# A change to a kernel

A Trainium2 kernel in raw Bass. Each change is traced through the code before it is run; then its result is given, and at the end why.

## The inputs

From the reference program:

~~~python
kernel_name = 'mk_metaformer_d1_conv_nchw128_r2_7d71d3'
_drawn_inputs = setup_inputs
def setup_inputs(seed: int=0):
    np.random.seed(seed)
    _w = jnp.asarray
    def _rec_inputs():
        import jax
        import jax.numpy as jnp
        _gk = jax.random.key(seed)
        x = 7.22e-05 + 1 * jax.random.normal(jax.random.fold_in(_gk, 1), (16, 64, 32, 32), jnp.float32)
        return x
    x = _rec_inputs()
    def _L0_conv_setup():
        import jax, jax.numpy as jnp
        import numpy as np
        from jax import lax
        def _conv2d_nchw(x, w, pad_h):
            return lax.conv_general_dilated(x, w, window_strides=(1, 1), padding=((pad_h, pad_h), (0, 0)), dimension_numbers=('NCHW', 'OIHW', 'NCHW'))
        key = jax.random.key(seed)
        ks = jax.random.split(key, 7)
        B, C, S, W = (16, 64, 32, 32)
        NH = 64
        return {'image': jax.random.normal(ks[0], (B, C, S, W), dtype=jnp.float32), 'w_itos': jax.random.normal(ks[1], (4 * NH, C, 3, 1), dtype=jnp.float32) * 0.05, 'b_itos': jax.random.normal(ks[2], (4 * NH,), dtype=jnp.float32) * 0.05, 'w_stos': jax.random.normal(ks[3], (4 * NH, NH, 3, 1), dtype=jnp.float32) * 0.05, 'b_stos': jax.random.normal(ks[4], (4 * NH,), dtype=jnp.float32) * 0.05, 'h0': jax.random.normal(ks[5], (NH, W, 1), dtype=jnp.float32), 'c0': jax.random.normal(ks[6], (NH, W, 1), dtype=jnp.float32)}
    _L0_conv_all = _L0_conv_setup()
    _L0_conv_in = {k: v for k, v in _L0_conv_all.items() if k in ('w_itos', 'b_itos', 'w_stos', 'b_stos', 'h0', 'c0')}
    del _L0_conv_all
    def _L0_ffn_setup():
        import jax, jax.numpy as jnp
        import numpy as np
        B, S, D, E, H, O, K = (256, 1024, 64, 32, 256, 64, 8)
        key = jax.random.key(seed)
        k0, k1, k2, k3 = jax.random.split(key, 4)
        x = jax.random.normal(k0, (B, S, D), dtype=jnp.float32)
        gate_w = jax.random.normal(k1, (E, D), dtype=jnp.float32) * (1.0 / np.sqrt(D))
        gate_b = jnp.zeros((E,), dtype=jnp.float32)
        weight1 = jax.random.uniform(k2, (E, D + 1, H), dtype=jnp.float32, minval=-1.0, maxval=1.0) * (1.0 / np.sqrt(D + 1))
        weight2 = jax.random.uniform(k3, (E, H + 1, O), dtype=jnp.float32, minval=-1.0, maxval=1.0) * (1.0 / np.sqrt(H + 1))
        return {'x': x, 'gate_w': gate_w, 'gate_b': gate_b, 'weight1': weight1, 'weight2': weight2}
    _L0_ffn_all = _L0_ffn_setup()
    _L0_ffn_in = {k: v for k, v in _L0_ffn_all.items() if k in ('gate_w', 'gate_b', 'weight1', 'weight2')}
    del _L0_ffn_all
    return {'x': x, 'L0_conv_w_itos': _L0_conv_in['w_itos'], 'L0_conv_b_itos': _L0_conv_in['b_itos'], 'L0_conv_w_stos': _L0_conv_in['w_stos'], 'L0_conv_b_stos': _L0_conv_in['b_stos'], 'L0_conv_h0': _L0_conv_in['h0'], 'L0_conv_c0': _L0_conv_in['c0'], 'L0_ffn_gate_w': _L0_ffn_in['gate_w'], 'L0_ffn_gate_b': _L0_ffn_in['gate_b'], 'L0_ffn_weight1': _L0_ffn_in['weight1'], 'L0_ffn_weight2': _L0_ffn_in['weight2']}
def setup_inputs(seed=0):
    import zlib
    import numpy as np
    out = dict(_drawn_inputs(seed))
    spreads = {'L0_ffn_gate_b': (0.0, 0.1)}
    factors = {'L0_conv_b_stos': 3.137,
     'L0_ffn_gate_w': 8.0,
     'L0_ffn_weight1': 8.0,
     'L0_ffn_weight2': 8.0}
    for name, (base, spread) in spreads.items():
        noise = np.random.default_rng([zlib.crc32(name.encode()), seed]).standard_normal(out[name].shape)
        drawn = base * np.exp(spread * noise) if base else spread * noise
        out[name] = jnp.asarray(drawn.astype(out[name].dtype))
    for name, factor in factors.items():
        out[name] = (out[name] * factor).astype(out[name].dtype)
    return out
~~~

## The kernel

This version passes the check below. Parts that the changes do not touch are left out, as marked.

~~~python
from contextlib import ExitStack
import concourse.bass as bass
from concourse import mybir
F32 = mybir.dt.float32
F16 = mybir.dt.float16
ACT = mybir.ActivationFunctionType
ALU = mybir.AluOpType
AX = mybir.AxisListType
B, C, S, W = 16, 64, 32, 32
E, K, H = 32, 8, 256
NB = B // 2
COLS = NB * W
RT = 4
TOK = RT * W
NT = S // RT
NG = NB // 2
QUAD = 4
GATES = 4 * C
GATE_ORDER = (3, 2, 0, 1)
PAD = W + 2
W_STACKS = ((0, 0, 0), (0, 1, 1), (1, 0, 0), (1, 1, 1), (1, 2, 2), (0, 0, 1), (1, 0, 1))
X_PARTS, H_PARTS, X_PAIR, H_PAIR = (0, 1), (2, 3, 4), 5, 6
EPS_CONV, EPS_FFN = 1e-6, 1e-5
DMA = 16
BN = 6
X_LOADS = ((0, 1), (1, 2), (2, 4), (4, 8))
AHEAD = 3
class Tile:
    def __init__(self, n, half, par):
        self.n, self.half, self.par = n, half, par
    def shift(self, d):
        p = self.par + d
        return Tile(self.n + d, self.half + p // 2, p % 2)
def known(v):
    return isinstance(v, int)
def wait(eng, sem, value):
    if not known(value) or value > 0:
        eng.wait_ge(sem, value)
def metaformer(nc, x, w_itos, b_itos, w_stos, b_stos, h0, c0, gate_w, gate_b, w1, w2, out, scratch0, scratch1):
    ctx = ExitStack()
    with ctx:
        def sb(name, shape, dt=F32):
            return ctx.enter_context(nc.sbuf_tensor(name, shape, dt))
        def sem(name):
            return ctx.enter_context(nc.semaphore(name))
# ... lines 46 to 114 left out
        psum = [ctx.enter_context(nc.psum_tensor(f"ps{i}", [128, 512], F32)) for i in range(8)]
# ... lines 116 to 118 left out
        PICK_BANKS = psum[4:6] + psum[0:2]
        HID_BANKS = psum[0:2] + psum[4:6]
        HT_BANKS = psum[2:4] + psum[6:8]
        Y_BANKS = psum[4:8]
# ... lines 123 to 146 left out
        s_r0t = sem("s_r0t")
        s_r0c = sem("s_r0c")
        s_scr0 = sem("s_scr0")
        s_rb = sem("s_rb")
# ... lines 151 to 174 left out
        s_r1 = sem("s_r1")
        s_rfs = sem("s_rfs")
        s_r1t = sem("s_r1t")
# ... lines 178 to 183 left out
        s_sub = sem("s_sub")
        s_exp = sem("s_exp")
        s_tope = sem("s_tope")
        s_unp = sem("s_unp")
        s_pick = sem("s_pick")
        s_pt = sem("s_pt")
        s_ptm = sem("s_ptm")
        s_pool = sem("s_pool")
        s_pe = sem("s_pe")
        s_po = sem("s_po")
        s_pot = sem("s_pot")
        s_hid = sem("s_hid")
        s_gelu = sem("s_gelu")
        s_ht = sem("s_ht")
        s_hte = sem("s_hte")
        s_o = sem("s_o")
        s_oe = sem("s_oe")
        s_ot = sem("s_ot")
        s_ob = sem("s_ob")
        s_y = sem("s_y")
        s_ye = sem("s_ye")
        s_out = [sem(f"s_out{p}") for p in range(2)]
        x_cm = x.rearrange("(a b) c s w -> a c b (s w)", a=2)
        out_cm = out.rearrange("(a b) c s w -> a c b (s w)", a=2)
        NSTK = 6
        def half(h):
            return slice(C * h, C * h + C)
        def hi_rows(h):
            return slice(C * h, C * h + C)
        def lo_rows(h):
            return slice(C * (1 - h), C * (1 - h) + C)
        block = ctx.enter_context(nc.Block())
        @block.sync
        def _(q):
            def load_x_in(t):
                q.wait_ge(s_p0t, 2 * t.n)
                for h in range(2):
                    q.dma_start(x_in[half(h), :, :], x_cm[h, :, :, bass.ds(t.n * TOK, TOK)]).then_inc(s_xin, DMA)
            def store_r0(t):
                q.wait_ge(s_r0c, t.n)
                q.dma_start(scratch0[t.par], r0t[:, t.par, :]).then_inc(s_scr0, DMA)
            def spread_r0(t):
                q.wait_ge(s_scr0, DMA * t.n)
                for h in range(2):
                    q.dma_start(rb[half(h), :, :], scratch0[t.par].rearrange("(b h) t -> h b t", h=2)[h]
                                .partition_broadcast(C)).then_inc(s_rb, DMA)
            def stack_x(t):
                for h in range(2):
                    q.wait_ge(s_xhi, 2 * t.n + h + 1)
                    hi = x_parts[t.par][h][hi_rows(h), :, :]
                    pair, below = x_pair[t.par][h], x_pair[1 - t.par][h]
                    q.dma_start(pair[0:C, 1:RT, :], hi[:, 0:RT - 1, :]).then_inc(s_stk, DMA)
                    q.dma_start(pair[C:2 * C, :, :], hi).then_inc(s_stk, DMA)
                    q.dma_start(below[0:C, 0:1, :], hi[:, RT - 1:RT, :]).then_inc(s_stk, DMA)
            def spread_r1(t):
                q.wait_ge(s_r1c, t.n + 1)
                q.dma_start(scratch1[:, :], r1t[:, :]).then_inc(s_scr1, DMA)
                q.wait_ge(s_scr1, DMA * (t.n + 1))
                r_g = scratch1.rearrange("(g q) t -> q g t", q=QUAD)
                for k in range(QUAD):
                    q.dma_start(rbf[E * k:E * k + E, :, :], r_g[k].partition_broadcast(E)).then_inc(s_rbf, DMA)
            def keep_x1(t):
                q.wait_ge(s_x1, RT * (t.n + 1))
                q.dma_start(xc[:, :, bass.ds(t.n, 1), :], x1t[:, t.par, :, :].unsqueeze(2)).then_inc(s_x1f, DMA)
            def phase(t, first=False, left=AHEAD):
                if not first and left >= AHEAD:
                    load_x_in(t.shift(AHEAD))
                if not first:
                    keep_x1(t.shift(-1))
                if left > 0:
                    stack_x(t.shift(1))
                if first:
                    store_r0(t.shift(2))
                if left > 1:
                    spread_r0(t.shift(2))
                if not first:
                    spread_r1(t.shift(-1))
                if left >= AHEAD:
                    store_r0(t.shift(AHEAD))
            t0, t7 = Tile(0, 0, 0), Tile(NT - 1, (NT - 1) // 2, 1)
            def load_x(k):
                a, b = X_LOADS[k]
                for h in range(2):
                    q.dma_start(xc[half(h), :, a:b, :], x_cm[h, :, :, a * TOK:b * TOK]
                                .rearrange("c b (n t) -> c b n t", t=TOK)).then_inc(s_x[k], DMA)
            load_x(0)
            for a in range(2):
                for n, w in enumerate((w_itos, w_stos)):
                    q.dma_start(w_rows[:, a, n, :], w[128 * a:128 * a + 128].rearrange("o c k one -> o (c k one)")) \
                        .then_inc(s_wld, DMA)
            load_x(1)
            for h in range(2):
                q.dma_start(h32[half(h), 1, :].rearrange("p (b w) -> p b w", w=W),
                            h0.rearrange("c w one -> c one w").to_broadcast([C, NB, W])).then_inc(s_init, DMA)
                q.dma_start(cell[half(h), 0, :].rearrange("p (b w) -> p b w", w=W),
                            c0.rearrange("c w one -> c one w").to_broadcast([C, NB, W])).then_inc(s_init, DMA)
            for h in range(2):
                for n, b in enumerate((b_itos, b_stos)):
                    q.dma_start(b_rows[:, n, half(h)], b.rearrange("(g c) -> g c", c=C)).then_inc(s_wld2, DMA)
            load_x(2)
            q.wait_ge(s_zero, 1)
            for h in range(2):
                q.dma_start(gw_rows[E * h:E * h + E, C * h:C * h + C], gate_w).then_inc(s_wld2, DMA)
            for k in range(QUAD):
                q.dma_start(gbias[E * k:E * k + E, :], gate_b.unsqueeze(1)).then_inc(s_wld2, DMA)
            q.dma_start(b2_rows[:, :], w2[:, H, :]).then_inc(s_wld2, DMA)
            stack_x(t0)
            store_r0(t0.shift(1))
            spread_r0(t0.shift(1))
            load_x(3)
            phase(t0, first=True)
            with q.Fori(0, (NT - 4) // 2) as k:
                t = Tile(2 * k + 1, k, 1)
                phase(t)
                phase(t.shift(1))
            for left in (2, 1, 0):
                phase(t7.shift(-left), left=left)
            keep_x1(t7)
            spread_r1(t7)
            q.dma_start(w1s[:, :, :], w1.rearrange("e k h -> k e h")).then_inc(s_w12, DMA)
            for k in range(2):
                q.dma_start(w2s[:, k, :, :], w2[:, 128 * k:128 * k + 128, :].rearrange("e k o -> k e o")) \
                    .then_inc(s_w12, DMA)
            for b in range(NB):
                q.wait_ge(s_ye, 2 * b + 2)
                for h in range(2):
                    q.dma_start(out_cm[h, :, b, :], y[half(h), b % 2, :]).then_inc(s_out[b % 2], DMA)
            for p in range(2):
                q.wait_ge(s_out[p], DMA * NB)
        @block.gpsimd
        def _(p):
            p.memset(gw_rows[:, :], 0.0).then_inc(s_zero, 1)
            p.memset(ident[:, :], 0.0).then_inc(s_const, 1)
            p.wait_ge(s_const, 1)
            p.affine_select(out=ident[:, :], in_=ident[:, :], compare_op=ALU.not_equal, fill=1.0,
                            base=0, pattern=[[-1, 128]], channel_multiplier=1).then_inc(s_const, 1)
            p.memset(pow_exp[:, :], -0.5).then_inc(s_const, 1)
            for par in range(2):
                for h in range(2):
                    p.memset(h_stk[par][h][:, :, :], 0.0).then_inc(s_const, 1)
                    p.memset(h_pair[par][h][:, :, :], 0.0).then_inc(s_const, 1)
            for h in range(2):
                p.memset(x_parts[1][h][:, RT - 1, :], 0.0).then_inc(s_const, 1)
                p.memset(x_pair[0][h][0:C, 0, :], 0.0).then_inc(s_const, 1)
            p.wait_ge(s_const, 15)
            def rsqrt0(t):
                p.wait_ge(s_fin0, 5 * (t.n + 1))
                if known(t.n) and t.n == 2:
                    p.wait_ge(s_xs, 2)
                elif not known(t.n) or t.n > 2:
                    p.wait_ge(s_r0t, t.n - 2)
                p.tensor_tensor(r0[:, t.par, :], v0[:, t.par, 1, :], pow_exp[:, :], ALU.pow).then_inc(s_r0, 1)
            def rsqrt1(t):
                p.wait_ge(s_fin1, 5 * (t.n + 1))
                p.tensor_tensor(r1[:, :], v1[:, 1, :], pow_exp[:, :], ALU.pow).then_inc(s_r1, 1)
            def residual(t, i):
                n = RT * t.n + i
                p.wait_ge(s_h32, n + 1)
                rows = slice(W * i, W * i + W)
                p.tensor_tensor(x1t[:, t.par, :, rows].unsqueeze(2), xc[:, :, bass.ds(t.n, 1), rows],
                                h32[:, i % 2, :].rearrange("p (b w) -> p b w", w=W).unsqueeze(2), ALU.add) \
                    .then_inc(s_x1, 1)
            def scale_logits(t):
                p.wait_ge(s_lgr, t.n + 1)
                p.wait_ge(s_rbf, QUAD * DMA * (t.n + 1))
                p.tensor_tensor(lg[:, :, bass.ds(t.n, 1), :], lgr[:, :, :].unsqueeze(2), rbf[:, :, :].unsqueeze(2),
                                ALU.mult).then_inc(s_lgm, 1)
            def scale_rows(t, before):
                p.wait_ge(s_rb, 2 * DMA * t.n)
                for h in range(2):
                    p.wait_ge(s_xlo[h], t.n)
                p.tensor_tensor(xr[:, :, :, :],
                                xc[:, :, 1:, :][:, :, bass.ds(before, 1), :]
                                .rearrange("p b n (s w) -> p (n s) b w", w=W),
                                rb[:, :, :].rearrange("p b (s w) -> p s b w", w=W), ALU.mult).then_inc(s_xr, 1)
            def lo_of_x(t):
                p.wait_ge(s_xhi, 2 * t.n + 1)
                p.tensor_tensor(x_parts[t.par][0][lo_rows(0), :, :],
                                xr[half(0), :, :, :].rearrange("p s b w -> p s (b w)"),
                                x_parts[t.par][0][hi_rows(0), :, :], ALU.subtract).then_inc(s_xlo[0], 1)
            def phase(t, first=False, left=AHEAD):
                residual(t, 0)
                if left > 0:
                    scale_rows(t.shift(1), t.n)
                residual(t, 1)
                if not first:
                    rsqrt1(t.shift(-1))
                if left > 0:
                    if first:
                        p.wait_ge(s_x1, 2)
                    else:
                        p.wait_ge(s_r1, t.n)
                    lo_of_x(t.shift(1))
                    p.wait_ge(s_xlo[0], t.n + 2)
                residual(t, 2)
                if left >= AHEAD:
                    rsqrt0(t.shift(AHEAD))
                residual(t, 3)
                if not first:
                    p.wait_ge(s_x1f, DMA * t.n)
                    scale_logits(t.shift(-1))
            t0, t7 = Tile(0, 0, 0), Tile(NT - 1, (NT - 1) // 2, 1)
            rsqrt0(t0)
            rsqrt0(t0.shift(1))
            rsqrt0(t0.shift(2))
            p.wait_ge(s_wt, len(W_STACKS))
            p.memset(pool_t[:, :, :], 0.0).then_inc(s_const2, 1)
            p.wait_ge(s_const2, 1)
            p.memset(pool_t[C:C + 1, :, :], 1.0).then_inc(s_const2, 1)
            p.wait_ge(s_const2, 2)
            phase(t0, first=True)
            p.wait_ge(s_x[-1], 2 * DMA)
            with p.Fori(0, (NT - 4) // 2) as k:
                t = Tile(2 * k + 1, k, 1)
                phase(t)
                phase(t.shift(1))
            for left in (2, 1, 0):
                phase(t7.shift(-left), left=left)
            rsqrt1(t7)
            scale_logits(t7)
        @block.scalar
        def _(a):
            def hi_of_x0():
                for h in range(2):
                    for k in range(2):
                        a.wait_ge(s_xst, k + 1)
                        ins = a.activation(x_parts[0][h][hi_rows(h), :, 4 * W * k:4 * W * k + 4 * W]
                                           .rearrange("p s (b w) -> p s b w", w=W),
                                           ps_t[k][half(h), :].rearrange("p (b s w) -> p s b w", s=RT, w=W), ACT.Copy)
                    ins.then_inc(s_xhi, 1)
            def hi_of_x(t):
                a.wait_ge(s_conv, RT * t.n - 3)
                for h in range(2):
                    a.wait_ge(s_xr, t.n)
                    a.activation(x_parts[t.par][h][hi_rows(h), :, :],
                                 xr[half(h), :, :, :].rearrange("p s b w -> p s (b w)"), ACT.Copy).then_inc(s_xhi, 1)
            def hi_part(n, slot, par):
                for h in range(2):
                    a.activation(h_stk[par][h][hi_rows(h), :, 1:W + 1],
                                 h32[half(h), slot, :].rearrange("p (b w) -> p b w", w=W), ACT.Copy) \
                        .then_inc(s_hhi, 1)
            def step(t, i, between=None):
                n, par = RT * t.n + i, i % 2
                a.wait_ge(s_gof, n + 1)
                wait(a, s_h32, n)
                a.activation(sg_o[:, :], ps_of[par][:, 0:COLS], ACT.Sigmoid, bias=bias[:, 3:4]).then_inc(s_so, 1)
                wait(a, s_cell, n)
                a.activation(sg_f[:, :], ps_of[par][:, COLS:2 * COLS], ACT.Sigmoid, bias=bias[:, 2:3]) \
                    .then_inc(s_sf, 1)
                a.wait_ge(s_h32, n + 1)
                hi_part(n, par, 1 - par)
                if between:
                    keep_tokens(between)
                a.wait_ge(s_gig, n + 1)
                a.activation(sg_i[:, :], ps_ig[par][:, 0:COLS], ACT.Sigmoid, bias=bias[:, 0:1]).then_inc(s_ig, 1)
                a.activation(th_g[:, :], ps_ig[par][:, COLS:2 * COLS], ACT.Tanh, bias=bias[:, 1:2]) \
                    .then_inc(s_ig, 1)
            def keep_tokens(t):
                for k in range(2):
                    a.wait_ge(s_ft, 2 * t.n + k + 1)
                    a.activation(xtok[:, bass.ds(t.n, 1), 8 * k:8 * k + 8, :].rearrange("p t b c -> p t (b c)"),
                                 ps_t[k][:, :].unsqueeze(1), ACT.Copy).then_inc(s_xtok, 1)
            def keep_logits(t):
                a.wait_ge(s_lg, t.n + 1)
                a.activation(lgr[:, :, :].rearrange("p g t -> p (g t)"), ps_lg[:, :], ACT.Copy).then_inc(s_lgr, 1)
            def phase(t, first=False, left=AHEAD):
                step(t, 0, between=None if first else t.shift(-1))
                step(t, 1)
                if left > 0:
                    hi_of_x(t.shift(1))
                step(t, 2)
                if not first:
                    keep_logits(t.shift(-1))
                step(t, 3)
# ... lines 458 to 466 left out
            a.wait_ge(s_wbias, 1)
            phase(t0, first=True)
            with a.Fori(0, (NT - 4) // 2) as k:
                t = Tile(2 * k + 1, k, 1)
                phase(t)
                phase(t.shift(1))
            for left in (2, 1, 0):
                phase(t7.shift(-left), left=left)
            keep_tokens(t7)
            a.wait_ge(s_lgm, NT - 1)
# ... lines 477 to 492 left out
        def _(v):
            def variances(t, st, var, s_bn, count, s_fin, eps):
                v.wait_ge(s_bn, count)
                v.tensor_tensor(var[:, 0, :], st[:, :, 1], st[:, :, 4], ALU.subtract).then_inc(s_fin, 1)
                v.tensor_scalar(var[:, 1, :], st[:, :, 2], 1.0 / C, eps, ALU.mult, ALU.add).then_inc(s_fin, 1)
                v.wait_ge(s_fin, 5 * t.n + 2)
                v.scalar_tensor_tensor(var[:, 2, :], var[:, 0, :], 0.25, var[:, 0, :], ALU.mult, ALU.mult) \
                    .then_inc(s_fin, 1)
                v.scalar_tensor_tensor(var[:, 3, :], st[:, :, 5], 1.0 / C, var[:, 1, :], ALU.mult, ALU.add) \
                    .then_inc(s_fin, 1)
                v.wait_ge(s_fin, 5 * t.n + 4)
                v.tensor_tensor(var[:, 1, :], var[:, 2, :], var[:, 3, :], ALU.add).then_inc(s_fin, 1)
            def stats0(t, banks, parts=(0, 1)):
                for k in parts:
                    if k == 0 and (not known(t.n) or t.n > 1):
                        v.wait_ge(s_r0, t.n - 1)
                    v.wait_ge(s_p0t, 2 * t.n + k + 1)
                    for b in range(8):
                        ins = v.bn_stats(st0[:, t.par, 8 * k + b, :], banks[k][:, C * b:C * b + C])
                    ins.then_inc(s_bn0, 1)
                if 1 in parts:
                    variances(t, st0[:, t.par, :, :], v0[:, t.par, :, :], s_bn0, 2 * t.n + 2, s_fin0, EPS_CONV)
            def scale_tokens0():
                v.wait_ge(s_r0, 1)
                for k in range(2):
                    v.tensor_tensor(xtok[:, 0, 8 * k:8 * k + 8, :], ps_t[k][:, :].rearrange("p (b c) -> p b c", c=C),
                                    r0[:, 0, 8 * k:8 * k + 8].unsqueeze(2).to_broadcast([128, 8, C]), ALU.mult) \
                        .then_inc(s_xs, 1)
            def keep_r0t(t):
                v.wait_ge(s_r0t, t.n)
                if not known(t.n) or t.n > 2:
                    v.wait_ge(s_scr0, DMA * (t.n - 2))
                v.tensor_copy(r0t[:, t.par, :], ps_r[0:B, 0:TOK]).then_inc(s_r0c, 1)
            def lo_of_x0():
                for h in range(2):
                    v.wait_ge(s_xhi, h + 1)
                    for k in range(2):
                        cols = slice(4 * W * k, 4 * W * k + 4 * W)
                        ins = v.tensor_tensor(x_parts[0][h][lo_rows(h), :, cols].rearrange("p s (b w) -> p s b w", w=W),
                                              ps_t[k][half(h), :].rearrange("p (b s w) -> p s b w", s=RT, w=W),
                                              x_parts[0][h][hi_rows(h), :, cols]
                                              .rearrange("p s (b w) -> p s b w", w=W), ALU.subtract)
                    ins.then_inc(s_xlo[h], 1)
            def lo_of_x(t):
                v.wait_ge(s_xhi, 2 * t.n + 2)
                v.tensor_tensor(x_parts[t.par][1][lo_rows(1), :, :],
                                xr[half(1), :, :, :].rearrange("p s b w -> p s (b w)"),
                                x_parts[t.par][1][hi_rows(1), :, :], ALU.subtract).then_inc(s_xlo[1], 1)
            def lo_part(n, slot, par):
                for h in range(2):
                    v.wait_ge(s_hhi, 2 * (n + 1) + h + 1)
                    v.tensor_tensor(h_stk[par][h][lo_rows(h), :, 1:W + 1],
                                    h32[half(h), slot, :].rearrange("p (b w) -> p b w", w=W),
                                    h_stk[par][h][hi_rows(h), :, 1:W + 1], ALU.subtract).then_inc(s_hlo, 1)
                for h in range(2):
                    hi = h_stk[par][h][hi_rows(h), :, 1:W + 1]
                    v.tensor_copy(h_pair[par][h][0:C, :, 1:W + 1], hi).then_inc(s_hpair, 1)
                    v.tensor_copy(h_pair[par][h][C:2 * C, :, 0:W], hi).then_inc(s_hpair, 1)
            def step(t, i):
                n, par = RT * t.n + i, i % 2
                v.wait_ge(s_so, n + 1)
                wait(v, s_cell, n)
                if not (known(t.n) and n < 2):
                    v.wait_ge(s_x1, n - 1)
                v.tensor_tensor(h32[:, par, :], cell[:, par, :], sg_o[:, :], ALU.mult).then_inc(s_h32, 1)
                lo_part(n, par, 1 - par)
                v.wait_ge(s_sf, n + 1)
                v.tensor_tensor(fc[:, :], sg_f[:, :], cell[:, par, :], ALU.mult).then_inc(s_prod, 1)
                v.wait_ge(s_ig, 2 * n + 2)
                v.tensor_tensor(ig[:, :], sg_i[:, :], th_g[:, :], ALU.mult).then_inc(s_prod, 1)
                v.wait_ge(s_prod, 2 * n + 2)
                v.tensor_tensor(cell[:, 1 - par, :], fc[:, :], ig[:, :], ALU.add).then_inc(s_cell, 1)
            def stats1(t):
                v.wait_ge(s_xtok, 2 * t.n + 2)
                for b in range(B):
                    ins = v.bn_stats(st1[:, b, :], xtok[:, bass.ds(t.n, 1), b, :].rearrange("p t c -> p (t c)"))
                ins.then_inc(s_bn1, 1)
                variances(t, st1, v1, s_bn1, t.n + 1, s_fin1, EPS_FFN)
            def keep_r1(t):
                v.wait_ge(s_r1, t.n + 1)
                v.tensor_copy(rfs[:, bass.ds(t.n, 1), :], r1[:, :].unsqueeze(1)).then_inc(s_rfs, 1)
                v.wait_ge(s_r1t, t.n + 1)
                v.tensor_copy(r1t[:, :], ps_r[0:B, 0:TOK]).then_inc(s_r1c, 1)
            def phase(t, first=False, left=AHEAD):
                ahead = t.shift(AHEAD)
                for i in range(RT):
                    step(t, i)
                    if i == 0 and first:
                        keep_r0t(t.shift(2))
                    if i == 0 and not first:
                        stats1(t.shift(-1))
                    if i == 1 and left >= AHEAD:
                        stats0(ahead, ps_t, (0,))
                    if i == 2 and not first:
                        keep_r1(t.shift(-1))
                    if i == 2 and left > 0:
                        lo_of_x(t.shift(1))
                    if i == 2 and left >= AHEAD:
                        stats0(ahead, ps_t, (1,))
                    if i == 3 and left >= AHEAD:
                        keep_r0t(ahead)
            t0, t7 = Tile(0, 0, 0), Tile(NT - 1, (NT - 1) // 2, 1)
            for k in range(QUAD):
                for h in range(2):
                    v.memset(mask[E * k:E * k + E, h:h + 1], float(k % 2 == h)).then_inc(s_mask, 1)
            stats0(t0, ps_t)
            stats0(t0.shift(1), psum[6:8])
            scale_tokens0()
            v.wait_ge(s_wld, 4 * DMA)
            for m in range(2):
                v.tensor_reduce(w_mean[:, m, :], w_rows[:, m, 0, :].rearrange("p (c k) -> p k c", k=3)[:, 0:2, :],
                                AX.X, ALU.add).then_inc(s_wstep, 1)
            v.wait_ge(s_wstep, 2)
            v.tensor_scalar(w_mean[:, :, :], w_mean[:, :, :], 1.0 / C, None, ALU.mult).then_inc(s_wstep, 1)
            v.wait_ge(s_wstep, 3)
            for n, (src, *taps) in enumerate(W_STACKS):
                for m in range(2):
                    for d, tap in enumerate(taps):
                        rows = w_rows[:, m, src, tap:3 * C:3]
                        dst = w_stack[:, m, n, C * d:C * d + C]
                        if src == 0:
                            v.tensor_scalar(dst, rows, w_mean[:, m, tap:tap + 1], None, ALU.subtract) \
                                .then_inc(s_wstep, 1)
                        else:
                            v.tensor_copy(dst, rows).then_inc(s_wstep, 1)
            keep_r0t(t0.shift(1))
            lo_of_x0()
            for n in range(len(W_STACKS)):
                v.wait_ge(s_whi, min(n // 2 * 2 + 2, len(W_STACKS)))
                v.tensor_tensor(w_lo[:, n, :], psum[n // 2][:, GATES * (n % 2):GATES * (n % 2) + GATES],
                                w_hi[:, n, :], ALU.subtract).then_inc(s_wlo, 1)
            v.wait_ge(s_wld2, (4 + 2 + QUAD + 1) * DMA)
            v.tensor_tensor(b_rows[:, 0, :], b_rows[:, 0, :], b_rows[:, 1, :], ALU.add).then_inc(s_gws, 1)
            v.tensor_reduce(gw_mean[:, :], gw_rows[:, :], AX.X, ALU.add).then_inc(s_gws, 1)
            v.wait_ge(s_gws, 2)
            v.tensor_scalar(gw_mean[:, :], gw_mean[:, :], 1.0 / C, None, ALU.mult).then_inc(s_gws, 1)
            v.wait_ge(s_gws, 3)
            for h in range(2):
                blk = gw_rows[E * h:E * h + E, C * h:C * h + C]
                v.tensor_scalar(blk, blk, gw_mean[E * h:E * h + E, :], None, ALU.subtract).then_inc(s_gws, 1)
            v.wait_ge(s_gwt, 1)
            v.tensor_copy(bias[:, :], ps_lg[:, 448:452]).then_inc(s_wbias, 1)
            v.tensor_copy(gw[:, :], ps_lg[:, 256:256 + 2 * E]).then_inc(s_gwc, 1)
            v.tensor_copy(b2[:, :], ps_lg[0:C, 384:384 + E]).then_inc(s_gwc, 1)
            v.wait_ge(s_init, 4 * DMA)
            lo_part(-1, 1, 0)
            stats0(t0.shift(2), ps_t)
            phase(t0, first=True)
            with v.Fori(0, (NT - 4) // 2) as k:
                t = Tile(2 * k + 1, k, 1)
                phase(t)
                phase(t.shift(1))
            for left in (2, 1, 0):
                phase(t7.shift(-left), left=left)
            stats1(t7)
            keep_r1(t7)
            def tokens(g):
                return lg[:, g, :, :].rearrange("p t k -> p (t k)")
            def best(g):
                v.max(top[:, g, :], tokens(g)).then_inc(s_top, 1)
                v.wait_ge(s_top, g + 1)
                v.tensor_tensor(gb_max[:, g:g + 1], top[:, g, 0:1], gbias[:, :], ALU.add).then_inc(s_sub, 1)
                v.wait_ge(s_sub, 2 * g + 1)
                v.tensor_tensor(gb_sub[:, g:g + 1], gbias[:, :], gb_max[:, g:g + 1], ALU.subtract).then_inc(s_sub, 1)
            def pick(g):
                v.wait_ge(s_exp, 2 * g + 2)
                wait(v, s_pick, g - 1)
                v.match_replace(unpicked[g % 2], top_e[:, g, :], tokens(g), 0.0).then_inc(s_unp, 1)
                v.reciprocal(rsum[:, g:g + 1], esum[:, g:g + 1]).then_inc(s_rsum, 1)
                v.wait_ge(s_unp, g + 1)
                v.tensor_tensor(tokens(g), tokens(g), unpicked[g % 2], ALU.subtract).then_inc(s_pick, 1)
            def keep_picks(g):
                wait(v, s_pool, g - 1)
                for k in range(2):
                    v.wait_ge(s_pt, 2 * g + k + 1)
                    scale = rfs[:, 4 * k:4 * k + 4, QUAD * g:QUAD * g + QUAD].unsqueeze(3) \
                        .to_broadcast([128, 4, QUAD, E])
                    v.tensor_tensor(pick_t[:, g % 2, 4 * k:4 * k + 4, :].rearrange("p t (q e) -> p t q e", e=E),
                                    PICK_BANKS[2 * (g % 2) + k][:, :].rearrange("p (t q e) -> p t q e", q=QUAD, e=E),
                                    scale, ALU.mult).then_inc(s_ptm, 1)
# ... lines 673 to 711 left out
            for n in range(2 * NB):
                b, k = n // 2, n % 2
                v.wait_ge(s_y, n + 1)
                if b >= 2 and k == 0:
                    v.wait_ge(s_out[b % 2], 2 * DMA * (b // 2))
                v.tensor_tensor(y[:, b % 2, 512 * k:512 * k + 512], Y_BANKS[n % 4][:, :],
                                xc[:, b, 4 * k:4 * k + 4, :].rearrange("p t k -> p (t k)"), ALU.add).then_inc(s_ye, 1)
        @block.tensor
        def _(pe):
            def turn(out_, in_, rows):
                return pe.transpose(out_, in_, ident[0:rows, 0:rows])
            def conv_rows(t, i):
                n, par = RT * t.n + i, i % 2
                if i == 0:
                    pe.wait_ge(s_stk, DMA * NSTK * (t.n + 1))
                    for h in range(2):
                        pe.wait_ge(s_xlo[h], t.n + 1)
                if not (known(t.n) and n < 2):
                    pe.wait_ge(s_ig, 2 * (n - 1))
                for gate in range(4):
                    bank = (ps_of, ps_ig)[gate // 2][par]
                    cols = slice(COLS * (gate % 2), COLS * (gate % 2) + COLS)
                    gate_w = slice(C * GATE_ORDER[gate], C * GATE_ORDER[gate] + C)
                    above = x_parts[1 - t.par if i == 0 else t.par]
                    for m, (w, stack, row) in enumerate(((w_hi[:, X_PARTS[0], gate_w], above, (i - 1) % RT),
                                                         (w_hi[:, X_PARTS[1], gate_w], x_parts[t.par], i),
                                                         (w_lo[:, X_PAIR, gate_w], x_pair[t.par], i))):
                        for h in range(2):
                            ins = pe.matmul(bank[half(h), cols], w, stack[h][:, row, :],
                                            start=gate % 2 == 0 and m == 0, stop=False)
                ins.then_inc(s_conv, 1)
            def conv_state(t, i, between=None):
                n, par = RT * t.n + i, i % 2
                pe.wait_ge(s_hlo, 2 * n + 2)
                for pair in range(2):
                    bank = (ps_of, ps_ig)[pair][par]
                    for m, (w, stack, tap) in enumerate([(w_hi, h_stk, 0), (w_hi, h_stk, 1), (w_hi, h_stk, 2),
                                                         (w_lo, h_stk, 2), (w_lo, h_pair, 0)]):
                        n_stack = H_PAIR if m == 4 else H_PARTS[tap]
                        if m == 4 and pair == 0:
                            pe.wait_ge(s_hpair, 4 * n + 4)
                        for gate in (2 * pair, 2 * pair + 1):
                            cols = slice(COLS * (gate % 2), COLS * (gate % 2) + COLS)
                            for h in range(2):
                                ins = pe.matmul(bank[half(h), cols], w[:, n_stack, C * GATE_ORDER[gate]:][:, 0:C],
                                                stack[par][h][:, :, tap:tap + W], start=False,
                                                stop=m == 4 and gate % 2 == 1)
                    ins.then_inc((s_gof, s_gig)[pair], 1)
                    if pair == 0 and between:
                        turn_x1(between)
            def turn_in(banks, image):
                for k in range(2):
                    for b in range(4):
                        ins = turn(banks[k][:, 128 * b:128 * b + 128], image(4 * k + b), 128)
                    ins.then_inc(s_p0t, 1)
            def turn_r0(t):
                pe.wait_ge(s_r0, t.n + 1)
                turn(ps_r[0:B, 0:TOK], r0[:, t.par, :], 128).then_inc(s_r0t, 1)
            def turn_x1(t):
                pe.wait_ge(s_x1, RT * (t.n + 1))
                for k in range(2):
                    for b in range(4):
                        ins = turn(ps_t[k][:, 128 * b:128 * b + 128], x1t[:, t.par, 4 * k + b, :], 128)
                    ins.then_inc(s_ft, 1)
            def logits(t):
                for g in range(NG):
                    for j in range(2):
                        ins = pe.matmul(ps_lg[C * j:C * j + C, TOK * g:TOK * g + TOK], gw[:, :],
                                        x1t[:, t.par, 2 * g + j, :], start=g == 0, stop=g == NG - 1)
                ins.then_inc(s_lg, 1)
            def turn_r1(t):
                pe.wait_ge(s_r1, t.n + 1)
                turn(ps_r[0:B, 0:TOK], r1[:, :], 128).then_inc(s_r1t, 1)
            def phase(t, first=False, left=AHEAD):
                for i in range(RT):
                    conv_state(t, i, between=None if first or i else t.shift(-1))
                    if i == 1 and left >= AHEAD:
                        if first:
                            pe.wait_ge(s_bn0, 2 * AHEAD)
                            turn_in(ps_t, lambda b: xc[:, b, AHEAD, :])
                        else:
                            pe.wait_ge(s_xtok, 2 * t.n)
                            pe.wait_ge(s_xin, 2 * DMA * t.n)
                            turn_in(ps_t, lambda b: x_in[:, b, :])
                    if i == 1 and not first:
                        logits(t.shift(-1))
                    if i < RT - 1:
                        conv_rows(t, i + 1)
                    elif left > 0:
                        conv_rows(t.shift(1), 0)
                    if i == 0 and first:
                        turn_r0(t.shift(2))
                    if i == 2 and not first:
                        turn_r1(t.shift(-1))
                    if i == 3 and left >= AHEAD:
                        turn_r0(t.shift(AHEAD))
            t0, t7 = Tile(0, 0, 0), Tile(NT - 1, (NT - 1) // 2, 1)
            pe.wait_ge(s_const, 2)
            pe.wait_ge(s_x[0], 2 * DMA)
            turn_in(ps_t, lambda b: xc[:, b, 0, :])
            pe.wait_ge(s_x[1], 2 * DMA)
            turn_in(psum[6:8], lambda b: xc[:, b, 1, :])
            for k in range(2):
                pe.wait_ge(s_xs, k + 1)
                for b in range(4):
                    ins = turn(ps_t[k][:, 128 * b:128 * b + 128],
                               xtok[:, 0, 8 * k + 2 * b:8 * k + 2 * b + 2, :].rearrange("p b c -> p (b c)"), 128)
                ins.then_inc(s_xst, 1)
            for n in range(len(W_STACKS)):
                pe.wait_ge(s_wstep, 3 + 4 * (n + 1))
                for m in range(2):
                    ins = turn(psum[n // 2][:, GATES * (n % 2) + 128 * m:][:, 0:128], w_stack[:, m, n, :], 128)
                ins.then_inc(s_wt, 1)
            turn_r0(t0.shift(1))
            pe.wait_ge(s_gws, 5)
            turn(ps_lg[:, 256:256 + 2 * E], gw_rows[:, :], 2 * E)
            turn(ps_lg[0:C, 384:384 + E], b2_rows[:, :], E)
            turn(ps_lg[:, 448:452], b_rows[:, 0, :], 4).then_inc(s_gwt, 1)
            pe.wait_ge(s_xlo[1], 1)
            pe.wait_ge(s_x[2], 2 * DMA)
            turn_in(ps_t, lambda b: xc[:, b, 2, :])
            pe.wait_ge(s_const, 15)
            pe.wait_ge(s_wlo, len(W_STACKS))
            conv_rows(t0, 0)
            pe.wait_ge(s_gwc, 2)
            phase(t0, first=True)
            with pe.Fori(0, (NT - 4) // 2) as k:
                t = Tile(2 * k + 1, k, 1)
                phase(t)
                phase(t.shift(1))
            for left in (2, 1, 0):
                phase(t7.shift(-left), left=left)
            turn_x1(t7)
            logits(t7)
            turn_r1(t7)
            def turn_picks(g):
                pe.wait_ge(s_pick, g + 1)
                wait(pe, s_ptm, 2 * (g - 1))
                for k in range(2):
                    for m in range(4):
                        ins = turn(PICK_BANKS[2 * (g % 2) + k][:, 128 * m:128 * m + 128], lg[:, g, 4 * k + m, :], 128)
                    ins.then_inc(s_pt, 1)
            def pool(g):
                pe.wait_ge(s_ptm, 2 * g + 2)
                for m in range(NT):
                    for k in range(QUAD):
                        ins = pe.matmul(psum[2][E * k:E * k + E, C * g:C * g + C], pick_t[:, g % 2, m, E * k:E * k + E],
                                        xtok[:, m, QUAD * g + k, :], start=g + m == 0,
                                        stop=g == NG - 1 and m == NT - 1)
                ins.then_inc(s_pool, 1)
            turn_picks(0)
            for g in range(NG):
                if g + 1 < NG:
                    turn_picks(g + 1)
                pool(g)
            pe.wait_ge(s_pe, 3)
            for g in range(NG):
                ins = turn(psum[3][0:C, 128 * g:128 * g + 128], pooled[:, g, :], 128)
            ins.then_inc(s_po, 1)
            pe.wait_ge(s_w12, 3 * DMA)
            pe.wait_ge(s_pot, 1)
            for k in range(4):
                for m in range(2):
                    for j in range(QUAD):
                        e = QUAD * (2 * k + m) + j
                        ins = pe.matmul(HID_BANKS[k][E * j:E * j + E, H * m:H * m + H], pool_t[:, e, :], w1s[:, e, :],
                                        start=m == 0, stop=m == 1)
# ... lines 879 to 885 left out
            for e in range(E):
                if e % 8 == 0:
                    pe.wait_ge(s_hte, e // 8 + 1)
                for k in range(2):
                    ins = pe.matmul(psum[0][0:C, B * e:B * e + B], w2s[:, k, e, :],
                                    hid_t[:, e // QUAD, k, E * (e % QUAD):E * (e % QUAD) + B],
                                    start=e + k == 0, stop=e == E - 1 and k == 1)
            ins.then_inc(s_o, 1)
            pe.wait_ge(s_oe, 1)
# ... lines 895 to 906 left out
_INS = ["x", "L0_conv_w_itos", "L0_conv_b_itos", "L0_conv_w_stos", "L0_conv_b_stos", "L0_conv_h0", "L0_conv_c0",
        "L0_ffn_gate_w", "L0_ffn_gate_b", "L0_ffn_weight1", "L0_ffn_weight2"]
def kernel(**inputs):
# ... lines 910 to 914 left out
    for name in _INS:
        a = np.ascontiguousarray(inputs[name])
        arrays[f"in_{name}"] = a
        args.append(nc.dram_tensor(f"in_{name}", a.shape, F32, kind="ExternalInput").ap())
    args.append(nc.dram_tensor("out", (B, C, S, W), F32, kind="ExternalOutput").ap())
    args.append(nc.dram_tensor("scratch0", (2, B, TOK), F32, kind="Internal").ap())
    args.append(nc.dram_tensor("scratch1", (B, TOK), F32, kind="Internal").ap())
# ... lines 922 to 925 left out
~~~

## The check

Each version is built for the chip and then run in the instruction-level simulator with its race detector on. The run must end, and the outputs must be finite and agree with the reference within bounds. A version can fail by a data race, a semaphore race, a deadlock, NaN or inf, wrong values, a read of memory that it has not written, or a refusal by the build. The simulator fills memory that was never written with NaN and refuses most reads of bytes that still belong to an earlier tile.

## Change 1, to the kernel above

~~~diff
--- before.py
+++ after.py
@@ -252,14 +252,11 @@
                     keep_x1(t.shift(-1))
                 if left > 0:
                     stack_x(t.shift(1))
-                if first:
+                if left > 1:
                     store_r0(t.shift(2))
-                if left > 1:
                     spread_r0(t.shift(2))
                 if not first:
                     spread_r1(t.shift(-1))
-                if left >= AHEAD:
-                    store_r0(t.shift(AHEAD))
             t0, t7 = Tile(0, 0, 0), Tile(NT - 1, (NT - 1) // 2, 1)
             def load_x(k):
                 a, b = X_LOADS[k]
@@ -376,9 +373,9 @@
                     lo_of_x(t.shift(1))
                     p.wait_ge(s_xlo[0], t.n + 2)
                 residual(t, 2)
+                residual(t, 3)
                 if left >= AHEAD:
                     rsqrt0(t.shift(AHEAD))
-                residual(t, 3)
                 if not first:
                     p.wait_ge(s_x1f, DMA * t.n)
                     scale_logits(t.shift(-1))
@@ -577,7 +574,7 @@
                 ahead = t.shift(AHEAD)
                 for i in range(RT):
                     step(t, i)
-                    if i == 0 and first:
+                    if i == 1 and left > 1:
                         keep_r0t(t.shift(2))
                     if i == 0 and not first:
                         stats1(t.shift(-1))
@@ -589,8 +586,6 @@
                         lo_of_x(t.shift(1))
                     if i == 2 and left >= AHEAD:
                         stats0(ahead, ps_t, (1,))
-                    if i == 3 and left >= AHEAD:
-                        keep_r0t(ahead)
             t0, t7 = Tile(0, 0, 0), Tile(NT - 1, (NT - 1) // 2, 1)
             for k in range(QUAD):
                 for h in range(2):
@@ -799,12 +794,12 @@
                         conv_rows(t, i + 1)
                     elif left > 0:
                         conv_rows(t.shift(1), 0)
-                    if i == 0 and first:
+                    if i == 0 and left > 1:
                         turn_r0(t.shift(2))
                     if i == 2 and not first:
+                        if left > 1:
+                            pe.wait_ge(s_r0c, t.n + 2)
                         turn_r1(t.shift(-1))
-                    if i == 3 and left >= AHEAD:
-                        turn_r0(t.shift(AHEAD))
             t0, t7 = Tile(0, 0, 0), Tile(NT - 1, (NT - 1) // 2, 1)
             pe.wait_ge(s_const, 2)
             pe.wait_ge(s_x[0], 2 * DMA)
~~~

### Trace

**Step 1. The hunks.**
- Sync `phase`: `store_r0(t+2)` now precedes `spread_r0(t+2)` whenever `left > 1`; `store_r0(t+3)` is gone. Touches r0t, scratch0, rb, s_r0c, s_scr0, s_rb.
- Gpsimd `phase`: `residual(t, 3)` now precedes `rsqrt0(t+3)`. Touches x1t, v0, r0, s_x1, s_r0.
- Vector `phase`: `keep_r0t(t+2)` runs after `step(t, 1)` when `left > 1`, and the i == 3 call is gone. Touches ps_r, r0t, s_r0t, s_r0c.
- Tensor `phase`: `turn_r0(t+2)` runs at i == 0 when `left > 1`, the i == 3 call is gone, and `pe.wait_ge(s_r0c, t.n + 2)` is added before `turn_r1(t-1)`. Touches ps_r.

**Step 2. Do the tile counts still match on every queue?** NT = 8. Phases run as t = 0, the loop with k = 0, 1 (t = 1..4), then t = 5, 6, 7 with left = 2, 1, 0.
- Transposes: tile 1 in the prologue, then t+2 for t = 0..5, so tiles 2..7. Before, it was 1, 2 and t+3 for t = 0..4, the same set.
- keep_r0t: the same tiles 1..7. store_r0: 1, then 2..7. spread_r0: 1, then 2..7.
- After tile m: s_r0t = m, s_r0c = m, s_scr0 = 16m, s_rb = 32m. `v.wait_ge(s_r0t, t.n)`, `q.wait_ge(s_r0c, t.n)` and `q.wait_ge(s_scr0, DMA * t.n)` fit.

**Step 3. Can the new PE wait be met?** In phase t it wants s_r0c >= t+2.
- t = 1 wants 3: Vector gives 3 in `keep_r0t(3)` after `step(1, 1)`. That step needs PE's `conv_state(1, 1)`, which precedes the wait at i == 2. `keep_r0t(3)` needs s_r0t >= 3 from PE's i == 0, also earlier.
- t = 3 wants 5 and t = 5 wants 7, from keep_r0t(5) and keep_r0t(7), with the same ordering.
- t = 6 and 7 have `left` of 1 and 0, so neither the wait nor the keep exists. Phase 0 is excluded by `not first`. The wait can always be met.

**Step 4. Does `turn_r0(t+2)` at i == 0 wait for something behind it?** It wants s_r0 >= t+3.
- t = 0: value 3 comes from `rsqrt0(2)` in the Pool prologue. It needs s_fin0 >= 15 from `stats0(t0.shift(2), ps_t)`, before Vector's phase 0, and s_xs >= 2.
- t = 1: value 4 comes from `rsqrt0(3)` at the end of Pool phase 0. It needs s_fin0 >= 20 from `stats0(ahead, ps_t, (1,))` at Vector's i == 2 of phase 0, and s_r0t >= 1.
- t = 3: `rsqrt0(5)` in phase 2 needs s_fin0 >= 30 and s_r0t >= 3; turn_r0(3) was in phase 1.
- t = 5: `rsqrt0(7)` in phase 4 needs s_fin0 >= 40 and s_r0t >= 5, given in phase 3.
- The preceding `residual(t-1, 3)` needs only h32 of step 4t-1. No cycle through PE's later work.

**Step 5. Does Vector stop for something that needs Vector?** `keep_r0t(t+2)` waits for PE's i == 0, where `conv_rows(t, 1)` needs s_ig >= 8t, the gates of step (t-1, 3). It also waits s_scr0 >= 16t: in phase 4 that is 64, store_r0(4), issued in sync phase 2. All of these lie behind Vector's position.

**Step 6. The sync queue and Pool together.** `scale_rows(t+1)` needs s_rb >= 32(t+1) from `spread_r0(t+1)` in sync phase t-1. That follows `store_r0(t+1)`, which needs s_r0c >= t+1 from Vector phase t-1, i == 1. Later work in sync phase t (`stack_x(t+1)`) waits on s_xhi, fed by s_xr, fed by that spread. The chain moves forward only.

**Step 7. Is ps_r overwritten before it is read?** ps_r is declared in omitted lines; its accesses here all go to `ps_r[0:B, 0:TOK]`.
- turn_r0(t+2) then turn_r1(t-1): the read by keep_r0t(t+2) is closed by the new wait.
- turn_r1(t-2) in phase t-1, then turn_r0(t+2) in phase t: PE first passes `conv_state(t, 0)` with s_hlo >= 8t+2, raised by step (t-1, 3). On Vector that lies after `keep_r1(t-2)` at i == 2. The Trainium skill's PSUM page states the Vector queue is strict FIFO.
- Does FIFO suffice for completion? Between them `variances` also waits on s_bn0 and s_fin0, raised by Vector instructions issued after keep_r1. The DVE page says a held or drained op does not start until the pipe empties but warns that this is no visibility fence; at least these intervening completed instructions separate the read from the signal.
- Phase 0's turn_r0(2), then turn_r0(3) in phase 1: s_r0 >= 4 comes from s_fin0 >= 20, whose stats0(3) follows keep_r0t(2).
- Phase 6's turn_r1(5) after turn_r1(4): s_hlo of step (5, 3) and later lies behind keep_r1(4).

**Step 8. r0, v0 and r0t slots.** rsqrt0(t+3) reuses the slot of tile t+1; `s_r0t >= t+1` means that transpose has finished. variances(t+3) rewrites v0 of tile t+1, and `stats0` waits s_r0 >= t+2, which is rsqrt0(t+1). keep_r0t(t+2) rewrites r0t of tile t; s_scr0 >= 16t closes it. Could a mix of stores meet that count? spread_r0(t) waits for 16t before store_r0(t+1) is issued, so no.

**Step 9. scratch0 and rb.** store_r0(t+2) rewrites the half that spread_r0(t) read. Just before it, stack_x(t+1) waits on s_xhi, behind s_xr of scale_rows(t+1), which waited s_rb >= 32(t+1). That covers spread t, and the same chain shows rb has been read before spread_r0(t+2).

**Step 10. What relied on the removed waits?** Sync no longer stops for s_r0c >= t+3 at the end of a phase.
- load_x_in(t+4) has its own s_p0t wait.
- keep_x1(t) waits s_x1 >= 4(t+1), after the residual reads of xc.
- stack_x(t+2) waits behind s_conv >= 4t+5, so conv_rows through (t+1, 0) have read x_pair.
- spread_r1(t) waits s_r1c >= t+1, reached through rsqrt1(t), which Pool issues after scale_logits(t-1). That multiply must be complete: PE and Vector reach s_r1 from a later Pool instruction on the same partitions and cores.

PE no longer waits at i == 3 for s_r0 >= t+4. Its next ps_t write, `turn_x1(t)`, waits s_x1 >= 4(t+1), from residual(t, 3), from step (t, 3). Vector issues that step after `v.wait_ge(s_bn, count)` has covered both stats0 parts. Closed.

**Step 11. Pool order.** residual(t, 3) and rsqrt0 share no buffer (x1t, xc, h32 against r0, v0, pow_exp). The `s_x1f` wait still follows residual(t, 3), so its relation to keep_x1 is as it was. Operands and engines are unchanged, so no rule is newly touched.

**Step 12. Forecast.** No count, slot or cycle fails. The riskiest new access is turn_r1(t-1) writing ps_r with tile t+2's transpose in it; `pe.wait_ge(s_r0c, t.n + 2)` closes it. The next is turn_r0(t+2) over keep_r1(t-2), closed by `pe.wait_ge(s_hlo, 2 * n + 2)`. The version should pass.

Verdict before the run: it passes the check (chance of passing: 88 in 100).

### Result

The version passed the check.

## Why change 1 passed

A near version failed with a data race:

~~~text
PsumBankConflict: PSUM bank conflict (core 0): PE WRITE(ps7) and the earlier DVE READ(ps7) both use PSUM bank 7, partitions 0-31, and nothing orders them: the earlier instruction is DVE instruction #235 and engine PE is only synchronized with DVE instructions through #231.
Prior Instruction I-1549 : DVE TensorCopy wait:S[s_scr0]>=R[DVE_tmp_1546] out=[dt.float32@r0t_set+128:[[256, 16], [1, 128]]] in=[dt.float32@ps7_set:[[512, 16], [1, 128]]]  update:S[s_r0c]++1
[cut]
~~~

From that version to this one:

~~~diff
--- before.py
+++ after.py
@@ -798,4 +798,6 @@
                         turn_r0(t.shift(2))
                     if i == 2 and not first:
+                        if left > 1:
+                            pe.wait_ge(s_r0c, t.n + 2)
                         turn_r1(t.shift(-1))
             t0, t7 = Tile(0, 0, 0), Tile(NT - 1, (NT - 1) // 2, 1)
~~~

`turn_r0`, `keep_r0t`, `turn_r1` and `keep_r1` all share `ps_r[0:B, 0:TOK]`. The change puts Vector's read of tile t+2's transpose after `step(t, 1)`, while PE overwrites the same place with `turn_r1(t-1)` at i == 2 of the same phase.

PE's other waits stop short of that read. `conv_state(t, 2)` wants s_hlo >= 8t+6, which `lo_part` inside `step(t, 1)` supplies. `conv_rows(t, 3)` wants s_ig >= 8t+4, the gates of that same step. The s_r1 >= t wait concerns Pool. None needs `keep_r0t(t+2)`, which Vector issues afterwards.

`pe.wait_ge(s_r0c, t.n + 2)` closes the gap, because the copy itself raises s_r0c. Its `left > 1` guard matches the phases in which the copy exists.

The near version differs only by lacking that guarded wait. Its message names a DVE TensorCopy from ps7 that updates s_r0c, DVE instruction #235, with PE synchronized only through #231. The copy fits `keep_r0t`; the PE write is likely `turn_r1`, which the message does not name.

The deciding rule, that a PE write and a DVE read of one bank and quadrant must be ordered, is in the message and on the Trainium skill's PSUM page.

On a chip. No chip run of this version is shown, and a pass in the simulator leaves that open.

The trace in hindsight. The forecast was right. Step 7 decided it by naming the new wait as what separates `keep_r0t(t+2)` from `turn_r1(t-1)`, and step 3 showed that the wait is always met: 3, 5 and 7 in phases 1, 3 and 5. It did not show that the wait is indispensable; the near run does. Step 7 rested on the left-out declaration of ps_r; the near message shows that the copy reads ps7. The pass settles, for the simulator, the doubt about same-engine completion between `keep_r1` and the s_hlo signal, and step 10's argument about the Pool multiply.

To carry over. When a PSUM evacuation is moved later in a loop body, check that the next PE write to that bank waits on a semaphore raised by the evacuation itself or by something ordered after it, not by work issued just before it. Check too that the wait's guard covers exactly the phases in which both the evacuation and that next write exist.
